# A change to a kernel

A Trainium2 kernel in raw Bass. Each change is traced through the code before it is run; then its result is given, and at the end why.

## The inputs

The reference program's inputs, by name, type and shape:

~~~text
x: float32 [4, 512, 128]
ctx_1024: float32 [4, 77, 128]
itok_BxS_0_1023: int32 [4, 512]
itok_BxS2_0_2047: int32 [4, 77]
mask_Bx1xSxS2_if1: int32 [4, 1, 512, 77]
L0_xattn_W_out: float32 [128, 128]
L0_xattn_b_out: float32 [128]
L0_ffn_W1: float32 [8, 128, 512]
L0_ffn_b1: float32 [8, 512]
L0_ffn_W2: float32 [8, 512, 128]
L0_ffn_b2: float32 [8, 128]
L0_ffn_Wr: float32 [128, 8]
L0_ffn_br: float32 [8]
L1_xattn_W_q: float32 [128, 128]
L1_xattn_b_q: float32 [128]
L1_xattn_W_k: float32 [128, 128]
L1_xattn_b_k: float32 [128]
L1_xattn_W_v: float32 [128, 128]
L1_xattn_b_v: float32 [128]
L1_ffn_router_w: float32 [128, 8]
L1_ffn_router_b: float32 [8]
L1_ffn_sw1: float32 [128, 256]
L1_ffn_sb1: float32 [256]
L1_ffn_sw2: float32 [256, 128]
L1_ffn_sb2: float32 [128]
L1_ffn_rw1: float32 [8, 128, 256]
L1_ffn_rb1: float32 [8, 256]
L1_ffn_rw2: float32 [8, 256, 128]
L1_ffn_rb2: float32 [8, 128]
L2_xattn_q1_w: float32 [128, 128]
L2_xattn_q2_w: float32 [128, 128]
L2_xattn_kv1_w: float32 [256, 128]
L2_xattn_kv2_w: float32 [256, 128]
L2_xattn_proj_w: float32 [128, 128]
L2_xattn_proj_b: float32 [128]
L2_xattn_norm_w: float32 [128]
L2_xattn_lambda_1: float32 [1, 16, 1, 1]
L2_xattn_lambda_2: float32 [1, 16, 1, 1]
L2_ffn_Wg: float32 [128, 8]
L2_ffn_bg: float32 [8]
L2_ffn_W1: float32 [8, 128, 512]
L2_ffn_b1: float32 [8, 512]
L2_ffn_W2: float32 [8, 512, 128]
L2_ffn_b2: float32 [8, 128]
L3_xattn_Wqkv: float32 [384, 128]
L3_xattn_Wout: float32 [128, 128]
L3_xattn_b_out: float32 [128]
L3_xattn_Wgate: float32 [128, 128]
L3_xattn_b_gate: float32 [128]
L3_xattn_gamma: float32 [128]
L3_xattn_beta: float32 [128]
L3_ffn_rms_weight: float32 [128]
L3_ffn_gate_w: float32 [8, 128]
L3_ffn_w1: float32 [8, 448, 128]
L3_ffn_w2: float32 [8, 128, 448]
L3_ffn_w3: float32 [8, 448, 128]
~~~

## The kernel

This version passes the check below. Parts that the changes do not touch are left out, as marked.

~~~python
from contextlib import ExitStack
import numpy as np
import concourse.bass as bass
from concourse import mybir
F32 = mybir.dt.float32
F32R = mybir.dt.float32r
I32 = mybir.dt.int32
U32 = mybir.dt.uint32
ALU = mybir.AluOpType
ACT = mybir.ActivationFunctionType
AX = mybir.AxisListType
P = 128
B, S, K, D = 4, 512, 77, 128
NT = B * S // P
TG = S // P
NG = NT // TG
H, HD = 16, D // 16
RG, HR = 4, 4
E = 8
LN_EPS = 1e-5
RMS_EPS = 1e-6
# ... lines 22 to 26 left out
FIRST_HALF = [TRIO * K * g for g in range(NTRIO)]
SECOND_HALF = [TRIO * K * (g + 1) - BW for g in range(NTRIO - 1)]
BLOCKS = [(g, FIRST_HALF[g], 0) for g in range(4)] + [(g, SECOND_HALF[g], 1) for g in range(4)]
# ... lines 30 to 35 left out
NVB = -(-NBLK // VB)
WIDE = [103, 103, HR * K - 206]
WIDE_AT = [0, 103, 206]
SLOTS = 256
TILES = 2 * B * S // SLOTS + E - 1
ROW = D + 1
# ... lines 42 to 73 left out
def build(nc, x_in, par_in, mask_in, w_in, out, sorted_rows_of, sorted_y):
    ctx = ExitStack()
    def sb(name, shape, dt=F32):
        return ctx.enter_context(nc.sbuf_tensor(name, shape, dt))
    def under(name, widths, skip=()):
        with ExitStack() as freed:
            tensors = []
            for i, n in enumerate(widths):
                if i < len(skip) and skip[i]:
                    freed.enter_context(nc.sbuf_tensor(f"{name}_skip{i}", [P, skip[i]], F32))
                tensors.append(freed.enter_context(nc.sbuf_tensor(f"{name}{i}", [P, n], F32R)))
            return tensors
    def plain_sem(name):
        return ctx.enter_context(nc.semaphore(name))
# ... lines 88 to 93 left out
        def at(self, n):
            return self.base + n
    def sem(name, total=1):
        return Signal(name, total)
    with ctx:
        X = sb("X", [P, NT, D])
# ... lines 100 to 107 left out
        par = sb("par", [P, NPAR])
        score = sb("score", [P, 3, H, K])
# ... lines 110 to 121 stand in the diff
        halves_of = {"L0x": regB[:, NT * K:4096], "L2x": regA[:, 2 * NT * ROW:], "L3x": regB[:, 4 * PACK["L2f"] + 4 * 512:]}
        vaug = sb("vaug", [K, B, HP, VW])
        vwide = sb("vwide", [P, 3, B, RG, 32])
# ... lines 125 to 136 left out
        mx = sb("mx", [P, 3, H])
        rec = sb("rec", [P, 2, HP])
        lam = sb("lam", [P, 1])
        minus_head = sb("minus_head", [P, HR * K], F32R)
        shiftT = sb("shiftT", [P, 512], F32R)
        oc = sb("oc", [P, 2, HP * HD])
        oss = sb("oss", [P, TG])
        osr = sb("osr", [P, TG])
        ocT = sb("ocT", [P, 2, P])
        gin = sb("gin", [P, 2, D])
        gdiff = sb("gdiff", [P, 2, D])
# ... lines 148 to 153 stand in the diff
        rc = free[:, 8 * NT * E:12 * NT * E].rearrange("p (a t e) -> p a t e", a=2, t=2 * NT)
# ... lines 155 to 175 left out
        earlier_sum = sb("earlier_sum", [P, 2, NT + 1, E])
# ... lines 177 to 181 left out
        PS = ctx.enter_context(nc.psum_tensor("PS", [P, 8, 512], F32))
        def pc(name, rows=P):
            at, n = COLUMN[name]
            return par[0:rows, at:at + n]
        ident = pc("ident")
# ... lines 187 to 191 left out
        emptied = {f: plain_sem(f"{f}_rows_emptied") for f in ("L2f", "L3f")}
# ... lines 193 to 195 left out
        a_step = plain_sem("scalar_step")
# ... lines 197 to 200 left out
            def one(self):
                self.n += 1
                return 1
# ... lines 204 to 422 left out
                    .then_inc(kv_first["q_ready"].sem, 1)
            keys_ready = {"L0x": (kv_read, 1), "L1x": (kv_read, 1), "L2x": (kv_read, 2)}.get(tag)
            return dict(parts=parts, pool=pool_ctx if tag == "L3x" else None, tensor_start=tensor_start,
                        vector_values=vector_values, vector_blocks=vector_blocks, vector_low=vector_low, keysT=keysT, kT_ready=keys_ready or (kT_ready, 1),
                        all_read=(kv_read, total))
        def norm_stage(tag, x_ready, twice=False, post=None, before=None):
# ... lines 429 to 550 left out
            def scalar_group(a, g, at=None):
# ... lines 552 to 557 left out
                if upper is not None:
                    nc.scalar.activation(upper[:, cols], src, ACT.Identity,
                                         scale=scale, bias=bias).then_inc(upper_ready.sem, 1)
# ... lines 561 to 567 left out
        def proj_stage(tag, xT_ready, ff):
# ... lines 569 to 571 left out
            q_used = sem("q_rotated" if tag == "L3x" else "q_copied", n * NG)
            q_up = sem("q_upper", {"L1x": 0, "L2x": 2 * NG, "L3x": NG}[tag])
# ... lines 574 to 580 stand in the diff
                    i = n * g + s
                    if i == 0 and tag != "L3x":
# ... lines 583 to 589 stand in the diff
                    nc.tensor.matmul(PS[:, bank(i), :], pc(ws[s]), xnT[:, g * 512:g * 512 + 512],
# ... lines 591 to 594 left out
            if tag == "L1x":
                def scalar_group(a, g):
                    a.wait_ge(q_psum.sem, q_psum.at(g + 1))
                    nc.scalar.activation(qa[:, g * 512:g * 512 + 512], PS[:, bank(g), :], ACT.Identity,
                                         bias=pc("L1x_bq")).then_inc(q_used.sem, 1)
# ... lines 600 to 637 left out
        def key_stage(tag, sets, kv):
            kb = kb_of[tag]
            key_halves = halves_of[tag][:, 0:2 * sets * B * K].rearrange("p (s u n) -> p s u n", s=sets, u=2)
            kb_ready = sem("kb_ready", 4 * sets)
# ... lines 642 to 646 left out
            def pool_key_halves(p, st):
# ... lines 648 to 652 left out
                for s in range(sets):
# ... lines 654 to 660 left out
                    nc.gpsimd.tensor_tensor(low, src, up, ALU.subtract).then_inc(p_step, st.one())
                p.wait_ge(p_step, st.n)
            def pool_spread(p, part):
                for s in range(sets):
                    for i in range(2):
                        spread_keys(p, part, (1, B)[part], s, i)
            def pool_keys(p, st):
                pool_key_halves(p, st)
# ... lines 669 to 675 stand in the diff
            scale = float(HD) ** -0.5
            kb = kb_of[tag]
# ... lines 678 to 690 stand in the diff
            att_ready = sem("attended", B)
            sq_ready = sem("squares", B)
            ss_psum = sem("square_sums", B)
            ss_read = sem("square_sums_read", B)
            rms_ready = sem("rms", B)
            y_psum = sem("wide_y", B)
            x_done = sem("x_done", NT)
            cleared = sem("maxima_rows_cleared", 1)
            constants = sem("wide_constants", 1)
            biased = sem("x_biased", NG)
            def pairs(i, ps):
                return [("max", 8 * i + p) for p in ps] if i < passes else []
            def finished(i):
                return i // 2 - 1 if i >= 2 and i % 2 == 0 else None
# ... lines 705 to 788 stand in the diff
                                         start=k == 0, stop=k == 2)
# ... lines 790 to 795 left out
                    last.then_inc(sums_psum.sem, 1)
# ... lines 797 to 815 stand in the diff
                        square_sums(n)
                    elif kind == "y":
                        project(n)
                    elif kind == "rows":
                        route["tensor_rows"](pe, n, bank_of(use))
                    elif kind == "logits":
                        route["tensor_logits"](pe, n, bank_of(use))
                    else:
# ... lines 824 to 854 stand in the diff
                    i, p = divmod(u, 8)
# ... lines 856 to 877 stand in the diff
                    quotient = (w_first, w_second)[s]
                    nc.vector.tensor_tensor(w_check, PS[:, 7, :], w_rec, ALU.mult).then_inc(v_step, st.one())
                    if s == 0:
                        ins = nc.vector.tensor_tensor(quotient, PS[:, 6, :], w_rec, ALU.mult)
                    else:
                        ins = nc.vector.scalar_tensor_tensor(quotient, PS[:, 6, :], lam[:, 0:1], w_rec, ALU.mult, ALU.mult)
                    ins.then_inc(sums_used.sem, 1)
                    v.wait_ge(v_step, st.n)
                def correct(i):
# ... lines 887 to 896 left out
                    nc.vector.tensor_tensor(w_att, w_second, w_first, ALU.subtract).then_inc(att_ready.sem, 1)
                    v.wait_ge(att_ready.sem, att_ready.at(b + 1))
                    nc.vector.tensor_tensor(w_sq, w_att, w_att, ALU.mult).then_inc(sq_ready.sem, 1)
                def mean_squares(b):
# ... lines 901 to 954 stand in the diff
                        a.wait_ge(sums_used.sem, sums_used.at(i))
                    nc.scalar.activation(w_ln, PS[:, 7, :], ACT.Ln).then_inc(a_step, st.one())
                    a.wait_ge(a_step, st.n)
                    nc.scalar.activation(w_rec, w_ln, ACT.Exp, scale=-1.0).then_inc(rec_ready.sem, 1)
                nc.scalar.preload_act_table_set("natural_log_exp_and_others")
                lead["scalar_group"](a, 3)
# ... lines 961 to 969 stand in the diff
                    if route["due"]("rows", n) is not None:
                        route["scalar_rows"](a, route["due"]("rows", n), bank_of(("rows", route["due"]("rows", n))))
            def pool_early(p, st):
                p.wait_ge(par_in_2, 16)
                ky["whole"](p, st)
                nc.gpsimd.memset(max_rows, 0.0).then_inc(cleared.sem, 1)
                nc.gpsimd.tensor_copy(minus_head[:, :], pc("minus_head")).then_inc(p_step, st.one())
                nc.gpsimd.tensor_scalar(pc("L2x_wo"), pc("L2x_wo"), pc("L2x_norm"), None, ALU.mult).then_inc(p_step, st.one())
                p.wait_ge(p_step, st.n)
                p.sem_inc(constants.sem, 1)
            def pool(p, st):
                def power(b):
                    p.wait_ge(ss_read.sem, ss_read.at(b + 1))
                    if b:
                        p.wait_ge(x_done.sem, x_done.at(TG * b))
                    nc.gpsimd.tensor_tensor(osr[:, :], oss[:, :], mhalf[:, 0:TG], ALU.pow).then_inc(rms_ready.sem, 1)
# ... lines 986 to 989 left out
                for b in range(B):
                    power(b)
                    if b < B - 1:
# ... lines 993 to 999 stand in the diff
            units = NT
            scale = {"L0x": float(D) ** -0.5, "L3x": 1.0}[tag]
            ky = key_stage(tag, sets, kv)
            kb_ready = ky["ready"]
# ... lines 1004 to 1007 left out
            exp_ready = sem("exp", units)
# ... lines 1009 to 1018 left out
            x_done = sem("x_done", NT)
# ... lines 1020 to 1051 left out
            def bank_of(use):
                return 4 + turn_of[use] % 2
# ... lines 1054 to 1089 left out
                            last = nc.tensor.transpose(PS[0:BW, bank_of(("exps", 3 * u + i)), (j % 4) * P:(j % 4) * P + P],
                                                       exps_of(u)[:, first:first + BW], ident)
# ... lines 1092 to 1119 left out
                    nc.tensor.matmul(y, pc("ones"), pc(f"{tag}_bias"), start=True, stop=False)
# ... lines 1121 to 1176 left out
                def maxima(u, between=None):
                    t = tile_of(u)
                    v.wait_ge(scores_ready.sem, scores_ready.at(u + 1))
                    ps = PS[:, 0:RG, 0:HR * K].rearrange("p r (h k) -> p r h k", h=HR)
                    dst = score[:, u % 3, :, :]
                    dst4 = dst.rearrange("p (r h) k -> p r h k", r=RG)
                    m = mx[:, u % 3, :]
                    if tag == "L0x":
                        other, op = bound[:, t, :], ALU.min
                    else:
                        other, op = pc("tbias")[:, (t % TG) * K:(t % TG) * K + K], ALU.add
                    nc.vector.tensor_tensor(dst4, ps, other.unsqueeze(1).unsqueeze(1).to_broadcast([P, RG, HR, K]), op)\
                        .then_inc(scores_used.sem, 1)
                    if between:
                        between()
                    v.wait_ge(scores_used.sem, scores_used.at(u + 1))
                    nc.vector.tensor_reduce(m, dst, AX.X, ALU.max).then_inc(to_shift.sem, 1)
# ... lines 1194 to 1257 left out
                def exps(u):
                    a.wait_ge(shifted.sem, shifted.at(u + 1))
                    nc.scalar.activation(score[:, u % 3, :, :], score[:, u % 3, :, :], ACT.Exp, scale=scale)\
                        .then_inc(exp_ready.sem, 1)
# ... lines 1262 to 1335 left out
            x_done = sem("x_done", NT)
# ... lines 1337 to 1402 left out
                def exps(b):
                    a.wait_ge(shifted.sem, shifted.at(b + 1))
                    nc.scalar.activation(score[:, b % 2, 0:TG, :], score[:, b % 2, 0:TG, :], ACT.Exp,
                                         scale=float(D) ** -0.5).then_inc(exp_ready.sem, 1)
# ... lines 1407 to 1433 left out
        def route_stage(tag, xT_ready):
            logits_psum = sem("logits", NG)
# ... lines 1436 to 1462 left out
                        nc.tensor.matmul(PS[:, 7, i * P:i * P + P], pc("before"), oh, start=True, stop=True)
                        last = nc.tensor.matmul(PS[:, 7, (2 + i) * P:(3 + i) * P], pc("ones"), oh, start=True, stop=True)
# ... lines 1465 to 1614 left out
            def vector_first(v):
                for g in range(NG):
                    xs = X[:, TG * g:TG * g + TG, :]
                    if tag == "L3f":
                        other = xn[:, TG * g:TG * g + TG, :]
                    else:
                        v.wait_ge(b2_psum.sem, b2_psum.at(g + 1))
                        other = PS[:, 6 + g % 2, :].rearrange("p (t d) -> p t d", d=D)
                    nc.vector.tensor_tensor(xs, xs, other, ALU.add).then_inc(x_first.sem, 1)
            return dict(tensor=tensor, tensor_counts=tensor_counts, tensor_b2=tensor_b2, vector=vector,
                        vector_first=vector_first, scalar=scalar, scalar_b2=scalar_b2, pool_clear=pool_clear, w_ready=w_ready, x_first=x_first,
                        logits=logits_psum)
        def values(ap, engine, most, waiter, ready):
            waiter.wait_ge(ready.sem, ready.at(1))
            return nc.values_load_multi_w_load_instructions(ap, engines=[engine], min_val=0, max_val=most)[1]
        def sparse_route(tag, x_ready):
# ... lines 1631 to 1636 stand in the diff
                            choose=(18, 24), second=(19, 25), ranks=(20, 26), place=(21,)),
                "L3f": dict(statistics=(6, 10, 14, 18), apply=(7, 11, 15), logits=(8, 12, 16), read=(9, 13, 17),
# ... lines 1639 to 1647 left out
            rows_ready = sem("rows_normalised", NT)
            rows_psum = sem("rows_psum", len(groups))
            rows_read = sem("rows_read", len(groups))
            logits_psum = sem("logits", len(groups))
            logits_read = sem("logits_read", len(groups))
            oh_ready = sem("onehots", len(parts))
            ranks_psum = sem("ranks", len(parts))
# ... lines 1655 to 1669 left out
            def tensor_rows(pe, g, bank):
                t0, t1 = groups[g]
                pe.wait_ge(rows_ready.sem, rows_ready.at(t1))
                for t in range(t0, t1):
                    last = nc.tensor.transpose(PS[:, bank, (t - t0) * P:(t - t0 + 1) * P], rows[:, 0, t, 0:D], ident)
                last.then_inc(rows_psum.sem, 1)
            def tensor_logits(pe, g, bank):
                t0, t1 = groups[g]
                pe.wait_ge(rows_read.sem, rows_read.at(g + 1))
                for t in range(t0, t1):
                    last = nc.tensor.matmul(PS[:, bank, (t - t0) * E:(t - t0 + 1) * E], xnT[:, t * P:t * P + P], pc(f"{tag}_wr"),
                                            start=True, stop=True)
                last.then_inc(logits_psum.sem, 1)
            def tensor_ranks(pe, part, bank):
                ranks_bank[part] = bank
                t0, t1 = parts[part]
                n = (t1 - t0) * E
                pe.wait_ge(oh_ready.sem, oh_ready.at(part + 1))
                place = PS[:, bank, 0:2 * n]
                nc.tensor.matmul(place, pc("before"), onehots[:, :, t0:t1, :], start=True, stop=False)
                nc.tensor.matmul(place, pc("ones"), earlier_sum[:, :, t0:t1, :], start=False, stop=False)
                nc.tensor.matmul(place[:, 0:n], pc("ones"), earlier_sum[:, 1, t0:t1, :], start=False, stop=False)
                last = nc.tensor.matmul(place[:, n:2 * n], pc("ones"), earlier_sum[:, 0, t0 + 1:t1 + 1, :], start=False, stop=True)
                if tag == "L2f":
                    within = PS[:, bank, 2 * n:4 * n]
                    nc.tensor.matmul(within, pc("before"), onehots[:, :, t0:t1, :], start=True, stop=False)
                    last = nc.tensor.matmul(within, pc("ones"), earlier_sum[:, :, t0:t1, :], start=False, stop=True)
                last.then_inc(ranks_psum.sem, 1)
            def scalar_rows(a, g, bank):
                a.wait_ge(rows_psum.sem, rows_psum.at(g + 1))
                scale = pc("L3f_rms") if tag == "L3f" else 1.0
                t0, t1 = groups[g]
                c = slice(t0, t1)
                nc.scalar.activation(xnT[:, t0 * P:t1 * P], PS[:, bank, 0:(t1 - t0) * P], ACT.Copy, scale=scale).then_inc(rows_read.sem, 1)
                nc.scalar.activation(rows[:, 1, c, 0:D], rows[:, 0, c, 0:D], ACT.Copy).then_inc(second_ready.sem, 1)
# ... lines 1705 to 1723 left out
                    nc.vector.tensor_scalar(rows[:, 0, t, 0:D], X[:, t, :], mv[:, t, 0:1], rstd[:, 1 if tag == "L3f" else 0, t:t + 1],
                                            ALU.subtract, ALU.mult).then_inc(rows_ready.sem, 1)
            def read_logits(v, st, g, bank):
                v.wait_ge(logits_psum.sem, logits_psum.at(g + 1))
                t0, t1 = groups[g]
                lg = logits_of[:, t0:t1, :]
                psum = PS[:, bank, 0:(t1 - t0) * E].rearrange("p (t e) -> p t e", e=E)
                if tag == "L3f":
                    nc.vector.tensor_copy(lg, psum).then_inc(logits_read.sem, 1)
                else:
                    nc.vector.tensor_tensor(lg, psum, pc(f"{tag}_br").unsqueeze(1).to_broadcast([P, t1 - t0, E]), ALU.add)\
                        .then_inc(logits_read.sem, 1)
# ... lines 1736 to 1867 left out
            def pool_tail(p):
                pool_scatter(p, 0, range(0, 4))
# ... lines 1870 to 1895 stand in the diff
                nc.vector.tensor_tensor(n_rows, counts[:, 4, 0:E], total[:, 1, :], ALU.add).then_inc(v_step, st.one())
                v.wait_ge(v_step, st.n)
                pairs = compared[:, 0:E * E].rearrange("p (e k) -> p e k", e=E)
# ... lines 1899 to 1901 left out
                nc.vector.tensor_reduce(n_tiles, pairs, AX.X, ALU.add).then_inc(v_step, st.one())
# ... lines 1903 to 1957 left out
        def sparse_stage(tag, ro, kv=None, after_nm=None, keys=None):
# ... lines 1959 to 2228 left out
        def ffn_stage(tag, nm, ro, kv=None, after_nm=None):
# ... lines 2230 to 2448 left out
        stages.append(dict(vector=constants_vector, pool=constants_pool))
# ... lines 2450 to 2454 left out
        stages.append(dict(tensor=tensor_start))
        def after(sm, base=0):
# ... lines 2457 to 2459 left out
        def add(st):
            stages.append({k: st.get(k) for k in ("tensor", "vector", "scalar", "pool")})
            return st
        x_ready = loaded
        x_dones = []
        sparse_syncs = []
        for layer in range(4):
# ... lines 2467 to 2514 left out
            else:
# ... lines 2516 to 2571 left out
                else:
# ... lines 2573 to 2580 left out
                    else:
# ... lines 2582 to 2596 left out
                        lead = dict(transpose_group=nm["transpose_group"], project=pj["tensor_group"], lower=pj["vector_group"], scalar_group=pj["scalar_group"])
                        norm_after_ffn["tensor_end"] = tensor_head
                        add(dict(scalar=scalar_head, vector=vector_head, pool=nm["pool"]))
                if layer >= 2:
# ... lines 2601 to 2607 stand in the diff
                        keys.update(whole=at["pool_keys"], halves=at["pool_key_halves"], spread=at["pool_spread"])
                    route_x["ready"] = after(at["x_done"])
# ... lines 2610 to 2614 left out
            kv = kv_stage(f"L{layer + 1}x") if layer < 3 else None
# ... lines 2616 to 2665 left out
    scale = n_out / n_in
    inv = 1.0 / scale
    kernel_scale = max(inv, 1.0)
    at = (np.arange(n_out, dtype=np.float64) + 0.5) * inv - 0.5
    x = np.abs(at[None, :] - np.arange(n_in, dtype=np.float64)[:, None]) / kernel_scale
    w = np.maximum(0.0, 1.0 - x)
    total = w.sum(axis=0, keepdims=True)
# ... lines 2673 to 2681 left out
    half = HD // 2
# ... lines 2683 to 2689 left out
        g, first, half = BLOCKS[j]
        own = first + np.arange(BW)
        own = np.where(own // (TRIO * K) == g, own, -1)
        if half:
            own = np.where(own >= FIRST_HALF[g] + BW, own, -1)
        head = own[:, None] // K
# ... lines 2696 to 2699 left out
    before = np.arange(P)[:, None] < np.arange(P)[None, :]
    head_of = np.arange(HR * K) // K
    minus_head = np.where(np.arange(P)[:, None] % 32 < 2 * HR, -1.0 * (np.arange(P)[:, None] % 32 % HR == head_of[None, :]), 0.0)
    head_cols = np.zeros((P, 3, 32), bool)
    for i, (at, w) in enumerate(zip(WIDE_AT, WIDE)):
        head_cols[0:w, i] = head_of[at:at + w, None] == np.arange(32)[None, :] // HD
    return dict(minus_head=minus_head, head_cols=head_cols.reshape(P, -1), ident=np.eye(P), heads=heads.reshape(P, RG, HR).sum(axis=1), headsc=heads * float(HD) ** -0.5, hmask=hmask, wrap=wrap, before=before, ones=np.ones((P, P)), cos=cos, sin=sin, tbias=tb,
                iota=np.tile(np.arange(E), (P, 1)), thresholds=np.tile(SLOTS * np.arange(E), (P, E)),
                earlier=np.tile((np.arange(E)[None, :] < np.arange(E + 1)[:, None]).reshape(1, -1), (P, 1)),
                tile_number=np.tile(np.arange(TILES), (P, 1)), region_start=np.tile(REGION * np.arange(E), (P, 1)),
                row_ids=np.arange(2 * NT)[None, :] // NT * NT * P + np.arange(2 * NT)[None, :] % NT + NT * np.arange(P)[:, None])
# ... lines 2711 to 2748 left out
    for name, (at, n) in COLUMN.items():
# ... lines 2750 to 2758 left out
        at = 0
# ... lines 2760 to 2784 left out
    sorted_rows_of = {f: nc.dram_tensor(f"{f}_sorted_x", (SORTED, ROW), F32).ap() for f in ("L2f", "L3f")}
# ... lines 2786 to 2791 left out
~~~

## The check

Each version is built for the chip and then run in the instruction-level simulator with its race detector on. The run must end, and the outputs must be finite and agree with the reference within bounds. A version can fail by a data race, a semaphore race, a deadlock, NaN or inf, wrong values, a read of memory that it has not written, or a refusal by the build. The simulator fills memory that was never written with NaN and refuses most reads of bytes that still belong to an earlier tile. The race detector takes semaphore waits and drains, with what follows from them, as order. Queue order serves between TensorE's matmuls and transposes, except in the row-tile case below; on another engine it does not order a compute instruction's write after an earlier compute instruction's read, whatever the distance. It also counts as data races, when nothing orders them, two engines on one PSUM bank and 32-partition quadrant, reads included; two matmuls from different row tiles of one tiling mode into one bank and quadrant; and two Pool instructions in which different Q7 cores both read or both write the same 16 partitions, the cores being counted from each operand's start partition. A wait on an engine's compute instruction covers its earlier compute instructions. Most reads of SBUF or PSUM bytes last written under another tensor's name are refused, padding included.

## Change 1, to the kernel above

~~~diff
--- before.py
+++ after.py
@@ -110,12 +110,21 @@
         hT = sb("hT", [P, 2, 4, 512])
         gact = score[:, 0, :, :].rearrange("p h k -> p (h k)")[:, 0:3 * SLOTS].rearrange("p (a n) -> p a n", a=3)
         kb_3 = under("kb_3", [2 * B * HR * K])[0]
+        q_stack_2, key_stack_1 = under("stack_a", [4 * 512, HR * RG * K], skip=[2 * NT * ROW])
+        key_pieces_a = under("key_pieces_a", [HR * K, HR * K], skip=[2 * NT * ROW + 4 * 512 + RG * HR * K])
         regA = sb("regA", [P, 8192])
         kb_0 = under("kb_0", [2 * B * HR * K], skip=[4096])[0]
         kb_2 = under("kb_2", [8 * H * K])[0]
         w_halves = under("w_halves", [4 * 512], skip=[4096 + 4 * H * K])[0]
         halves_3 = under("halves_3", [8 * 4 * 112], skip=[(2 * NT + 16) * ROW + 8 * D])[0]
         halves_2 = under("halves_2", [4 * 512], skip=[4 * PACK["L2f"]])[0]
+        q_stack_0 = under("q_stack_0", [4 * 512], skip=[2 * B * HR * K])[0]
+        q_stack_1, key_stack_0 = under("stack_b", [4 * 512, RG * HR * K], skip=[6 * B * HR * K])
+        key_piece_b = under("key_piece_b", [HR * K], skip=[2 * B * HR * K + 4 * 512])[0]
+        key_piece_c = under("key_piece_c", [HR * K], skip=[6 * B * HR * K + 4 * 512 + RG * HR * K])[0]
+        q_stacks = [q_stack_0, q_stack_1, q_stack_2]
+        key_stacks = [key_stack_0, key_stack_1]
+        key_stack_2 = [key_piece_b, key_piece_c] + key_pieces_a
         regB = sb("regB", [P, 11264])
         kb_of = {tag: kb[:, :].rearrange("p (s n) -> p s n", s=s)[:, :, 0:2 * B * HR * K].rearrange("p s (u b h k) -> p s u b h k", u=2, h=HR, k=K)
                  for tag, s, kb in (("L0x", 1, kb_0), ("L2x", 2, kb_2), ("L3x", 1, kb_3))}
@@ -148,6 +157,7 @@
         score_flat = score[:, :, :, :].rearrange("p u h k -> p (u h k)")
         max_rows = score_flat[:, 0:4 * P].rearrange("p (j g c) -> p j g c", j=TG, g=RG)
         w_rec, w_first, w_second, w_att, w_sq, w_ln = (score_flat[:, 512 * i:512 * i + 512] for i in range(1, 7))
+        maxima_of = score_flat[:, 7 * 512:7 * 512 + TG * H].rearrange("p (j h) -> p j h", j=TG)
         w_check = sb("w_check", [P, 512])[:, :]
         free = score[:, 1:3, :, :].rearrange("p u h k -> p (u h k)")
         rt = free[:, 0:8 * NT * E].rearrange("p (a t e) -> p a t e", a=8, t=NT)
@@ -574,7 +584,7 @@
             q_sum = sem("q_sum", NG if tag == "L3x" else 0)
             q_ready = sem("q_ready", NG if tag == "L3x" else 0)
             def bank(i):
-                return {"L1x": (2, 3, 6, 7)[i % 4], "L2x": (0, 2, 6, 0)[i // 2 % 4] + i % 2, "L3x": 4 + i % 2}[tag]
+                return {"L1x": (2, 3, 6, 7)[i % 4], "L2x": (0, 2, 6, 6)[i // 2 % 4] + i % 2, "L3x": 4 + i % 2}[tag]
             def tensor_group(pe, g):
                 pe.wait_ge(xT_ready.sem, xT_ready.at(g + 1))
                 for s in range(n):
@@ -583,7 +593,7 @@
                         read, n_read = ff["hidden_read"]
                         pe.wait_ge(read.sem, read.at(n_read))
                     if i >= 4 and tag == "L2x":
-                        need, n_need = (xT_ready, NG) if g == 2 else (q_used, 2)
+                        need, n_need = (xT_ready, NG) if g == 2 else (q_used, 6)
                         pe.wait_ge(need.sem, need.at(n_need))
                     elif i >= 2 and tag == "L3x":
                         pe.wait_ge(q_used.sem, q_used.at(i - 1))
@@ -669,7 +679,7 @@
                 for part in range(2):
                     pool_spread(p, part)
             return dict(ready=kb_ready, whole=pool_keys, halves=pool_key_halves, spread=pool_spread)
-        def wide_stage(tag, q_ready, kv, nm, lead, sums_read, route):
+        def wide_stage(tag, q_ready, kv, nm, lead, frees, route):
             sets = 2
             passes = B * sets
             steps = 3 * passes
@@ -678,13 +688,22 @@
             ky = key_stage(tag, sets, kv)
             kb_ready = ky["ready"]
             q = [(x_up, x_low), (q2_up, q2_low)]
+            def q_stack(i):
+                return q_stacks[i % 3][:, :].rearrange("p (r n) -> p r n", r=RG)
+            def key_stack(i, r):
+                if i % 3 == 2:
+                    return key_stack_2[r][:, :]
+                return key_stacks[i % 3][:, r * HR * K:(r + 1) * HR * K]
+            stack_rows = [sem(f"stack_rows{n}", 16 * 24 * len(range(n, passes, 3))) for n in range(3)]
+            stack_ones = [sem(f"stack_ones{n}", 16 * RG) for n in range(3)]
+            stack_shift = sem("stack_shift", 16 * RG * passes)
             max_psum = sem("maxima_psum", 8 * passes)
             max_read = sem("maxima_read", 8 * passes)
-            rows_ready = sem("maxima_split", TG * passes)
+            rows_ready = sem("maxima_split", passes)
             turn_psum = sem("maxima_turned", passes)
             shift_ready = sem("shift", passes)
-            prod_ready = sem("products", steps)
-            exp_ready = sem("wide_exp", steps)
+            prod_ready = sem("products", 2 * steps)
+            exp_ready = sem("wide_exp", 2 * steps)
             sums_psum = sem("wide_sums", steps)
             rec_ready = sem("wide_reciprocal", passes)
             sums_used = sem("wide_sums_used", passes)
@@ -705,84 +724,106 @@
             def extras(n):
                 i, k = divmod(n, 3)
                 b = finished(i)
-                parts = [[], [], []]
+                parts = [[], [], [], []]
                 if k == 0:
-                    parts[0] += pairs(i + 1, (2,))
-                    parts[1] += pairs(i + 1, (3,))
+                    parts[0] += pairs(i + 1, (3,))
+                    parts[1] += pairs(i + 1, (4,))
+                    parts[3] += pairs(i + 1, (5,))
                 if k == 1:
-                    parts[0] += pairs(i + 1, (4, 5))
-                    parts[1] += pairs(i + 1, (6,))
-                    parts[2] += pairs(i + 1, (7,))
+                    parts[0] += pairs(i + 1, (6,))
+                    parts[1] += pairs(i + 1, (7,))
+                    if i + 1 < passes:
+                        parts[3].append(("turn", i + 1))
                     if b is not None:
-                        parts[2].append(("ss", b))
+                        parts[3].append(("ss", b))
                 if k == 2:
-                    if i + 1 < passes:
-                        parts[0].append(("turn", i + 1))
+                    parts[0] += pairs(i + 2, (0,))
+                    parts[1] += pairs(i + 2, (1,))
                     if b is not None:
-                        parts[0].append(("y", b))
-                    parts[1] += pairs(i + 2, (0,))
-                    parts[2] += pairs(i + 2, (1,))
+                        parts[2].append(("y", b))
+                    parts[3] += pairs(i + 2, (2,))
                 for kind in ("rows", "logits", "ranks"):
                     if route["due"](kind, n) is not None:
                         parts[2].append((kind, route["due"](kind, n)))
                 return parts
-            head = [("max", p) for p in range(8)] + [("turn", 0)] + [("max", 8), ("max", 9)]
-            uses = head + [use for n in range(steps + 3) for part in extras(n) for use in part]
-            banks = {"max": (4, 5), "turn": (4,), "ss": (5,), "y": (5,), "rows": (4,), "logits": (5,), "ranks": (4,)}
-            freed = {"max": (max_read, 1), "turn": (shift_ready, 1), "ss": (ss_read, 1), "y": (x_done, TG),
+            def of_step(n):
+                parts = extras(n)
+                own = [[("prod", 2 * n + h)] if n < steps else [] for h in range(2)]
+                return own[0] + parts[0] + own[1] + parts[1] + parts[2] + parts[3]
+            head = [("max", p) for p in range(8)] + [("turn", 0)] + [("max", 8 + p) for p in range(3)]
+            uses = head + [use for n in range(steps + 3) for use in of_step(n)]
+            freed = {"prod": (exp_ready, 1), "max": (max_read, 1), "turn": (shift_ready, 1), "ss": (ss_read, 1), "y": (x_done, TG),
                      "rows": (route["rows_read"], 1), "logits": (route["logits_read"], 1), "ranks": (route["ranks_read"], 1)}
             def bank_of(use):
-                return banks[use[0]][0]
+                return 2 * (uses.index(use) % 3)
             def wait_for_banks(pe, use):
                 at = uses.index(use)
-                for bank in banks[use[0]]:
-                    before = [other for other in uses[:at] if bank in banks[other[0]]]
-                    if before:
-                        kind, n = before[-1]
-                        free, each = freed[kind]
-                        pe.wait_ge(free.sem, free.at(each * (n + 1)))
+                if at >= 3:
+                    kind, n = uses[at - 3]
+                    free, each = freed[kind]
+                    pe.wait_ge(free.sem, free.at(each * (n + 1)))
+            def loaded_rows(i):
+                return stack_rows[i % 3].sem, stack_rows[i % 3].at(16 * 24 * (i // 3 + 1))
+            def sync(sp):
+                def rows(i):
+                    b, s = divmod(i, sets)
+                    up, low = q[s]
+                    done = stack_rows[i % 3].sem
+                    sp.wait_ge(q_ready.sem, q_ready.at(sets * b + s + 1))
+                    sp.wait_ge(kb_ready.sem, kb_ready.at(2 * sets if b == 0 else 4 * sets))
+                    if i >= 3:
+                        sp.wait_ge(prod_ready.sem, prod_ready.at(6 * (i - 2)))
+                    for m, (half, u_k) in enumerate(((up, 0), (low, 0), (up, 1))):
+                        for r in range(RG):
+                            dims, at = slice(32 * r, 32 * r + 32), slice(32 * m, 32 * m + 32)
+                            sp.dma_start(key_stack(i, r)[at, :], kb[dims, s, u_k, b, :, :].rearrange("p h k -> p (h k)")).then_inc(done, 16)
+                            sp.dma_start(q_stack(i)[at, r, :], half[dims, 512 * b:512 * b + 512]).then_inc(done, 16)
+                def shift_rows(i):
+                    sp.wait_ge(shift_ready.sem, shift_ready.at(i + 1))
+                    for r in range(RG):
+                        sp.dma_start(q_stack(i)[96:96 + 2 * HR, r, :], shiftT[32 * r:32 * r + 2 * HR, :]).then_inc(stack_shift.sem, 16)
+                sp.wait_ge(constants.sem, constants.at(1))
+                for read, n_read in frees:
+                    sp.wait_ge(read.sem, read.at(n_read))
+                rows(0)
+                for n in range(3):
+                    for r in range(RG):
+                        sp.dma_start(key_stack(n, r)[96:96 + 2 * HR, :], minus_head[0:2 * HR, :]).then_inc(stack_ones[n].sem, 16)
+                rows(1)
+                shift_rows(0)
+                for i in range(2, passes + 1):
+                    if i < passes:
+                        rows(i)
+                    shift_rows(i - 1)
             def tensor(pe):
                 def maxima(u):
                     i, p = divmod(u, 8)
-                    (b, s), (j, h) = divmod(i, sets), divmod(p, 2)
-                    t = TG * b + j
-                    pe.wait_ge(q_ready.sem, q_ready.at(sets * b + s + 1))
-                    pe.wait_ge(kb_ready.sem, kb_ready.at(2 * sets if b == 0 else 4 * sets))
-                    up, low = q[s]
-                    for m, (half, u_k) in enumerate(((up, 0), (up, 1), (low, 0))):
-                        for r in (2 * h, 2 * h + 1):
-                            dims = slice(32 * r, 32 * r + 32)
-                            last = nc.tensor.matmul(PS[:, 4 + r % 2, 0:HR * K], half[dims, t * P:t * P + P], kb[dims, s, u_k, b, :, :],
-                                                    start=m == 0, stop=m == 2)
+                    j, h = divmod(p, 2)
+                    pe.wait_ge(*loaded_rows(i))
+                    for r in (2 * h, 2 * h + 1):
+                        last = nc.tensor.matmul(PS[:, bank_of(("max", u)) + r % 2, 0:HR * K], q_stack(i)[0:96, r, j * P:j * P + P],
+                                                key_stack(i, r)[0:96, :], start=True, stop=True)
                     last.then_inc(max_psum.sem, 1)
                 def turn(i):
-                    pe.wait_ge(rows_ready.sem, rows_ready.at(TG * (i + 1)))
+                    pe.wait_ge(rows_ready.sem, rows_ready.at(i + 1))
                     for j in range(TG):
-                        last = nc.tensor.transpose(PS[:, 4, j * P:j * P + P], max_rows[:, j, :, :].rearrange("p g c -> p (g c)"), ident)
+                        last = nc.tensor.transpose(PS[:, bank_of(("turn", i)), j * P:j * P + P], max_rows[:, j, :, :].rearrange("p g c -> p (g c)"), ident)
                     last.then_inc(turn_psum.sem, 1)
-                def products(n):
+                def products(n, h):
                     i, k = divmod(n, 3)
-                    b, s = divmod(i, sets)
-                    up, low = q[s]
-                    w, at, cols = WIDE[k], WIDE_AT[k], slice(512 * b, 512 * b + 512)
-                    if n:
-                        pe.wait_ge(exp_ready.sem, exp_ready.at(n))
-                    for m, (half, u_k) in enumerate(((up, 0), (up, 1), (low, 0))):
-                        for r in range(RG):
-                            dims = slice(32 * r, 32 * r + 32)
-                            nc.tensor.matmul(PS[0:w, r, :], kb[dims, s, u_k, b, :, :].rearrange("p h k -> p (h k)")[:, at:at + w], half[dims, cols],
-                                             start=m == 0, stop=False)
-                    if k == 0:
-                        pe.wait_ge(shift_ready.sem, shift_ready.at(i + 1))
-                    for r in range(RG):
-                        dims = slice(32 * r, 32 * r + 32)
-                        last = nc.tensor.matmul(PS[0:w, r, :], minus_head[dims, at:at + w], shiftT[dims, :], start=False, stop=True)
+                    w, at = WIDE[k], WIDE_AT[k]
+                    if k == 0 and h == 0:
+                        pe.wait_ge(stack_shift.sem, stack_shift.at(16 * RG * (i + 1)))
+                        pe.wait_ge(stack_ones[i % 3].sem, stack_ones[i % 3].at(16 * RG))
+                    for r in (2 * h, 2 * h + 1):
+                        last = nc.tensor.matmul(PS[0:w, bank_of(("prod", 2 * n + h)) + r % 2, :], key_stack(i, r)[0:96 + 2 * HR, at:at + w],
+                                                q_stack(i)[0:96 + 2 * HR, r, :], start=True, stop=True)
                     last.then_inc(prod_ready.sem, 1)
                 def values(n):
                     i, k = divmod(n, 3)
                     if k == 0 and i:
                         pe.wait_ge(sums_used.sem, sums_used.at(i))
-                    pe.wait_ge(exp_ready.sem, exp_ready.at(n + 1))
+                    pe.wait_ge(exp_ready.sem, exp_ready.at(2 * (n + 1)))
                     w = WIDE[k]
                     for r in range(RG):
                         nc.tensor.matmul(PS[32 * r:32 * r + 32, 6, :], vwide[0:w, k, i // sets, r, :], hT[0:w, n % 2, r, :],
@@ -797,19 +838,21 @@
                 def square_sums(b):
                     pe.wait_ge(sq_ready.sem, sq_ready.at(b + 1))
                     for j in range(TG):
-                        last = nc.tensor.matmul(PS[:, 5, j:j + 1], w_sq[:, j * P:j * P + P], pc("ones")[:, 0:1], start=True, stop=True)
+                        last = nc.tensor.matmul(PS[:, bank_of(("ss", b)), j:j + 1], w_sq[:, j * P:j * P + P], pc("ones")[:, 0:1], start=True, stop=True)
                     last.then_inc(ss_psum.sem, 1)
                 def project(b):
                     pe.wait_ge(att_ready.sem, att_ready.at(b + 1))
                     pe.wait_ge(constants.sem, constants.at(1))
                     for j in range(TG):
-                        last = nc.tensor.matmul(PS[:, 5, j * P:j * P + P], w_att[:, j * P:j * P + P], pc("L2x_wo"), start=True, stop=True)
+                        last = nc.tensor.matmul(PS[:, bank_of(("y", b)), j * P:j * P + P], w_att[:, j * P:j * P + P], pc("L2x_wo"), start=True, stop=True)
                     last.then_inc(y_psum.sem, 1)
                 def do(use):
                     kind, n = use
                     wait_for_banks(pe, use)
                     if kind == "max":
                         maxima(n)
+                    elif kind == "prod":
+                        products(*divmod(n, 2))
                     elif kind == "turn":
                         turn(n)
                     elif kind == "ss":
@@ -824,31 +867,30 @@
                         route["tensor_ranks"](pe, n, bank_of(use))
                 read, n_read = kv["all_read"]
                 pe.wait_ge(read.sem, read.at(n_read))
-                read, n_read = sums_read
-                pe.wait_ge(read.sem, read.at(n_read))
+                for read, n_read in frees:
+                    pe.wait_ge(read.sem, read.at(n_read))
+                lead["transpose_group"](pe, 3)
+                lead["project"](pe, 2)
                 for use in head:
+                    if use == ("max", 0):
+                        pe.wait_ge(q_ready.sem, q_ready.at(2 * sets))
                     if use == ("turn", 0):
-                        pe.wait_ge(q_ready.sem, q_ready.at(sets * NG))
-                        pe.wait_ge(constants.sem, constants.at(1))
+                        lead["project"](pe, 3)
                     do(use)
-                    if use == ("max", 1):
-                        lead["transpose_group"](pe, 3)
-                        lead["project"](pe, 2)
-                    if use == ("max", 3):
-                        lead["project"](pe, 3)
                 for n in range(steps + 3):
-                    first, middle, end = extras(n)
-                    if n < steps:
-                        products(n)
-                    for use in first:
-                        do(use)
+                    parts = extras(n)
+                    for h in range(2):
+                        if n < steps:
+                            do(("prod", 2 * n + h))
+                        for use in parts[h]:
+                            do(use)
                     if 0 < n <= steps:
                         values(n - 1)
-                    for use in middle:
+                    for use in parts[2]:
                         do(use)
                     if 0 < n <= steps:
                         sums(n - 1)
-                    for use in end:
+                    for use in parts[3]:
                         do(use)
             def vector(v, st):
                 def maxima(u):
@@ -856,22 +898,23 @@
                     if i >= passes:
                         return
                     j, h = divmod(p, 2)
-                    m = mx[:, (u // 2) % 3, :]
                     v.wait_ge(max_psum.sem, max_psum.at(u + 1))
-                    ps = PS[:, 4:6, 0:HR * K].rearrange("p r (h k) -> p r h k", h=HR)
-                    nc.vector.tensor_reduce(m[:, 8 * h:8 * h + 8].rearrange("p (r h) -> p r h", r=2), ps, AX.X, ALU.max).then_inc(max_read.sem, 1)
-                    if h == 0:
+                    bank = bank_of(("max", u))
+                    ps = PS[:, bank:bank + 2, 0:HR * K].rearrange("p r (h k) -> p r h k", h=HR)
+                    nc.vector.tensor_reduce(maxima_of[:, j, 8 * h:8 * h + 8].rearrange("p (r h) -> p r h", r=2), ps, AX.X, ALU.max)\
+                        .then_inc(max_read.sem, 1)
+                    if p < 7:
                         return
                     v.wait_ge(max_read.sem, max_read.at(u + 1))
                     if i:
                         v.wait_ge(turn_psum.sem, turn_psum.at(i))
-                    elif j == 0:
+                    else:
                         v.wait_ge(cleared.sem, cleared.at(1))
-                    m = m.rearrange("p (g h) -> p g h", g=RG)
-                    up = max_rows[:, j, :, 0:HR]
+                    m = maxima_of.rearrange("p j (g h) -> p j g h", g=RG)
+                    up = max_rows[:, :, :, 0:HR]
                     nc.vector.tensor_copy(up.bitcast(F32R), m).then_inc(v_step, st.one())
                     v.wait_ge(v_step, st.n)
-                    nc.vector.tensor_tensor(max_rows[:, j, :, HR:2 * HR], m, up, ALU.subtract).then_inc(rows_ready.sem, 1)
+                    nc.vector.tensor_tensor(max_rows[:, :, :, HR:2 * HR], m, up, ALU.subtract).then_inc(rows_ready.sem, 1)
                 def divide(i):
                     s = i % sets
                     v.wait_ge(rec_ready.sem, rec_ready.at(i + 1))
@@ -901,54 +944,54 @@
                     v.wait_ge(ss_psum.sem, ss_psum.at(b + 1))
                     if b:
                         v.wait_ge(rms_ready.sem, rms_ready.at(b))
-                    nc.vector.tensor_scalar(oss[:, :], PS[:, 5, 0:TG], 1.0 / D, RMS_EPS, ALU.mult, ALU.add).then_inc(ss_read.sem, 1)
+                    nc.vector.tensor_scalar(oss[:, :], PS[:, bank_of(("ss", b)), 0:TG], 1.0 / D, RMS_EPS, ALU.mult, ALU.add).then_inc(ss_read.sem, 1)
                 def finish(b):
                     v.wait_ge(biased.sem, biased.at(b + 1))
                     v.wait_ge(rms_ready.sem, rms_ready.at(b + 1))
                     v.wait_ge(y_psum.sem, y_psum.at(b + 1))
                     for j in range(TG):
                         t = TG * b + j
-                        nc.vector.scalar_tensor_tensor(X[:, t, :], PS[:, 5, j * P:j * P + P], osr[:, j:j + 1], X[:, t, :], ALU.mult, ALU.add)\
+                        nc.vector.scalar_tensor_tensor(X[:, t, :], PS[:, bank_of(("y", b)), j * P:j * P + P], osr[:, j:j + 1], X[:, t, :], ALU.mult, ALU.add)\
                             .then_inc(x_done.sem, 1)
-                for p in range(10):
+                for p in range(11):
                     maxima(p)
-                    if p in (1, 3, 5):
-                        lead["lower"](v, p // 2 + 1)
+                    if p in (1, 5, 7):
+                        lead["lower"](v, (1, 5, 7).index(p) + 1)
                 for n in range(steps + 3):
                     i, k = divmod(n, 3)
                     b = finished(i)
                     route["vector_step_first"](v, st, n, bank_of)
                     if k == 0:
-                        maxima(8 * (i + 1) + 2)
-                        maxima(8 * (i + 1) + 3)
+                        for p in (3, 4, 5):
+                            maxima(8 * (i + 1) + p)
                     if k == 1:
-                        maxima(8 * (i + 1) + 4)
+                        maxima(8 * (i + 1) + 6)
+                        maxima(8 * (i + 1) + 7)
                         if i:
                             divide(i - 1)
-                        maxima(8 * (i + 1) + 5)
-                        if i:
                             correct(i - 1)
-                        maxima(8 * (i + 1) + 6)
-                        maxima(8 * (i + 1) + 7)
                         if b is not None:
                             mean_squares(b)
                     if k == 2:
+                        maxima(8 * (i + 2))
+                        maxima(8 * (i + 2) + 1)
                         if b is not None:
                             finish(b)
-                        maxima(8 * (i + 2))
-                        maxima(8 * (i + 2) + 1)
+                        maxima(8 * (i + 2) + 2)
                     route["vector_step"](v, st, n)
             def scalar(a, st):
                 def exps(n, h):
                     w = WIDE[n % 3]
-                    a.wait_ge(prod_ready.sem, prod_ready.at(n + 1))
+                    a.wait_ge(prod_ready.sem, prod_ready.at(2 * n + h + 1))
                     if n >= 2:
                         a.wait_ge(sums_psum.sem, sums_psum.at(n - 1))
-                    ins = nc.scalar.activation(hT[0:w, n % 2, 2 * h:2 * h + 2, :], PS[0:w, 2 * h:2 * h + 2, :], ACT.Exp, scale=scale)
-                    ins.then_inc(*((exp_ready.sem, 1) if h else (a_step, st.one())))
+                    bank = bank_of(("prod", 2 * n + h))
+                    nc.scalar.activation(hT[0:w, n % 2, 2 * h:2 * h + 2, :], PS[0:w, bank:bank + 2, :], ACT.Exp, scale=scale).then_inc(exp_ready.sem, 1)
                 def shift(i):
                     a.wait_ge(turn_psum.sem, turn_psum.at(i + 1))
-                    nc.scalar.activation(shiftT[:, :], PS[:, 4, :], ACT.Copy).then_inc(shift_ready.sem, 1)
+                    if i:
+                        a.wait_ge(stack_shift.sem, stack_shift.at(16 * RG * i))
+                    nc.scalar.activation(shiftT[:, :], PS[:, bank_of(("turn", i)), :], ACT.Copy).then_inc(shift_ready.sem, 1)
                 def reciprocal(i):
                     a.wait_ge(sums_psum.sem, sums_psum.at(3 * (i + 1)))
                     if i:
@@ -961,9 +1004,9 @@
                 shift(0)
                 for n in range(steps + 3):
                     if n < steps:
-                        exps(n, 0)
                         if n % 3 == 2 and n // 3 + 1 < passes:
                             shift(n // 3 + 1)
+                        exps(n, 0)
                         exps(n, 1)
                     if n % 3 == 0 and 0 < n <= steps:
                         reciprocal(n // 3 - 1)
@@ -993,7 +1036,7 @@
                         route["pool_power"](p, b)
                     if b == B - 2:
                         route["pool_scatter"](p, 0, range(4 * TG))
-            return dict(tensor=tensor, vector=vector, scalar=scalar, pool=pool, pool_early=pool_early, x_done=x_done)
+            return dict(tensor=tensor, vector=vector, scalar=scalar, pool=pool, pool_early=pool_early, sync=sync, x_done=x_done)
         def attention_stage(tag, q_ready, q_per, kv, after_nm, route=None, plain_ready=None, own=None):
             kb = kb_of[tag]
             sets = 1
@@ -1631,6 +1674,7 @@
             groups = [(0, 4), (4, 8), (8, 12), (12, 16)]
             parts = [(0, 8), (8, 12), (12, 16)]
             late = len(groups) - 1
+            late_banks = {"L2f": (6, 7, 6, 7), "L3f": (0, 1, 2, 3)}[tag]
             last_part = len(parts) - 1
             step_of = {
                 "L2f": dict(statistics=(8, 14, 20, 26), apply=(9, 15, 21), rows=(10, 16, 22), logits=(11, 17, 23), read=(12, 18, 24),
@@ -1870,26 +1914,26 @@
                 pool_power(p, 2)
                 pool_scatter(p, 0, range(4, 16))
             def late_tensor(pe):
-                tensor_rows(pe, late, 0)
-                tensor_logits(pe, late, 1)
-                tensor_ranks(pe, last_part, 2)
-                nc.tensor.matmul(PS[:, 3, 0:2 * E], pc("ones"), earlier_sum[:, :, NT, :], start=True, stop=True)\
+                tensor_rows(pe, late, late_banks[0])
+                tensor_logits(pe, late, late_banks[1])
+                tensor_ranks(pe, last_part, late_banks[2])
+                nc.tensor.matmul(PS[:, late_banks[3], 0:2 * E], pc("ones"), earlier_sum[:, :, NT, :], start=True, stop=True)\
                     .then_inc(totals_psum.sem, 1)
             def late_scalar(a, st):
-                scalar_rows(a, late, 0)
+                scalar_rows(a, late, late_banks[0])
                 a.wait_ge(gap_ready.sem, gap_ready.at(1))
                 nc.scalar.activation(gate[:, 2, :], gate[:, 2, :], ACT.Exp).then_inc(exp_ready.sem, 1)
             def late_vector(v, st):
                 apply(v, st, late)
                 if tag == "L2f":
                     place(v, st, last_part - 1, ranks_bank[last_part - 1])
-                read_logits(v, st, late, 1)
+                read_logits(v, st, late, late_banks[1])
                 choose(v, st, last_part)
                 choose_second(v, st, last_part)
                 nc.vector.tensor_tensor(gate[:, 2, :], top[:, 1, :], top[:, 0, :], ALU.subtract).then_inc(gap_ready.sem, 1)
-                place(v, st, last_part, 2)
+                place(v, st, last_part, late_banks[2])
                 v.wait_ge(totals_psum.sem, totals_psum.at(1))
-                total = PS[:, 3, 0:2 * E].rearrange("p (a e) -> p a e", a=2)
+                total = PS[:, late_banks[3], 0:2 * E].rearrange("p (a e) -> p a e", a=2)
                 n_rows, n_tiles, gap, start = counts[:, 0, 0:E], counts[:, 1, 0:E], counts[:, 2, 0:E], counts[:, 3, :]
                 nc.vector.tensor_copy(counts[:, 4, 0:E], total[:, 0, :]).then_inc(v_step, st.one())
                 v.wait_ge(v_step, st.n)
@@ -2601,7 +2645,8 @@
                     route_x = {}
                     route = sparse_route(f"L{layer}f", lambda v, t, r=route_x: r["ready"](v, t))
                     if layer == 2:
-                        at = add(wide_stage(tag, pj["ready"], kv, nm, lead, ff["sums_read"], route))
+                        at = add(wide_stage(tag, pj["ready"], kv, nm, lead, [ff["hidden_read"], ff["sums_read"]], route))
+                        sparse_syncs.append(at["sync"])
                         keys.update(early=at["pool_early"])
                     else:
                         at = add(attention_stage(tag, pj["ready"], pj["per"], kv, next_norm, route, nm["plain_ready"], own))
~~~

### Trace

1. The hunks in order.
 - Allocation: `q_stacks`, `key_stacks` and `key_stack_2` are placed under regA and regB.
 - `maxima_of` goes into `score_flat` 3584..3648.
 - `proj_stage`: for L2x, project group 3 moves from banks 0/1 to banks 6/7, and its wait goes from `q_used` 2 to `q_used` 6.
 - `wide_stage`: new stack semaphores, with `prod_ready` and `exp_ready` doubled. `rows_ready` becomes one per pass.
 - `extras` has four parts, and a three-pair bank rotation covers PSUM banks 0 to 5. A `sync` body of DMAs fills the stacks.
 - Tensor body: maxima and products are stacked matmuls, and the head order and its waits change.
 - Vector body: the maxima order changes, and `lead["lower"]` moves from after p = 1, 3, 5 to after p = 1, 5, 7.
 - Scalar body: `exps` per half, `shift` with a wait on `stack_shift`.
 - Route: `late_banks` is (6, 7, 6, 7) for L2f and (0, 1, 2, 3) for L3f.
 - Stage list: `frees` holds two signals, and `sync` is appended to `sparse_syncs`.

2. Placement. 2*NT*ROW = 4128.
 - In regA, q_stack_2 is 4128..6176, key_stack_1 is 6176..7408, and the two pieces end below 8192.
 - In regB, kb_2 has stride 4928 per set and uses 0..2464 and 4928..7392. q_stack_0 is 2464..4512 and key_piece_b ends at 4820, inside the first gap. q_stack_1 is 7392..9440, key_stack_0 ends at 10672, and key_piece_c ends at 10980, below 11264.
 - These tensors add no space, since they lie under existing regions.

3. Could q_stack_2 overwrite key halves that are still being spread? `halves_of["L2x"]` starts at regA 4128 and takes 2·2·4·77 = 1232 columns, so it overlaps q_stack_2 at 4128..5360. `rows(2)` has b = 1 and waits `kb_ready.at(2 * sets if b == 0 else 4 * sets)`, that is 8. `pool_spread` runs 2·2 spreads per part and 8 in all, so the full count stands behind that wait. The body of `spread_keys` is left out.

4. Stack counts. Each `rows(i)` issues 3·4·2 = 24 DMAs at 16 each, matching `16 * 24 * (i // 3 + 1)`. Reuse at i = 3 waits `prod_ready` 6, which is all six half-steps of pass 0. At i = 7 it waits 30, which is pass 4. Stack rows 0..96 plus 8 shift rows give a contraction of 104, within 128 partitions. The matmul slices start at partition 0. The operands are F32R tensors, and the outputs are 308 or 512 columns, within one bank.

5. Could `maxima_of` be overwritten while its reader runs? It is written for pass 1 by max 8. In the head, max 8 follows `("turn", 0)`, and `turn` waits `rows_ready.at(i + 1)`, the increment of the last reader. Vector then waits `max_psum` 9, which comes later on the PE, so the chain holds. In the steady state, turn i+1 is in `parts[3]` of k = 1 and max 0 of pass i+2 comes at k = 2, the same order.

6. Bank rotation. In the head, max 0 takes banks 0/1, max 1 takes 2/3, max 2 takes 4/5, and max 3 takes 0/1 after `max_read` 1. The index-minus-3 rule guards each pair inside the stage. The first three uses carry no such wait, so earlier tenants must be drained by other lines. Project group 0 used banks 0/1 and group 1 used 2/3. The line meant to drain them is `if use == ("max", 0): pe.wait_ge(q_ready.sem, q_ready.at(2 * sets))`, a wait for 4, or two groups of two.

7. Who brings `q_ready` to 4? The stage takes `pj["ready"]`, and the old maxima waited `q_ready.at(sets * b + s + 1)` before reading both `up` and `low`. For that to order the read of `low`, the count must follow the write of `low`. The lead dict has `lower=pj["vector_group"]`, a Vector routine, and the wide Vector body calls it for groups 1, 2 and 3. Project's `q_used` total is `n * NG` = 8 for L2x, and the new wait of 6 for group 3 likewise means that three groups have been consumed. The body of `vector_group` is left out. Nothing printed lets group 1's low halves be finished before `lead["lower"](v, 1)`.

8. Run the two queues by hand.
 - PE: `transpose_group(3)`, `project(2)`, then the wait for `q_ready` 4, then max 0, max 1, and so on.
 - Vector: `maxima(0)` begins with `v.wait_ge(max_psum.sem, max_psum.at(u + 1))`, that is 1. `maxima(1)` waits for 2. Only then, at p = 1, does `lead["lower"](v, (1, 5, 7).index(p) + 1)` call group 1.
 - `max_psum` 1 comes from PE max 0, which is behind `q_ready` 4. With group 0 lowered by the earlier head, `q_ready` stands at 2.
 - So PE waits for Vector's lower(1), and Vector waits for PE's max 0. In the old code max 0 needed only `q_ready` 1, and `q_ready` 8 was asked for only before turn 0.

9. Could another engine supply the count? Scalar runs `lead["scalar_group"](a, 3)`, so groups 0..2 of the upper halves come earlier. An uppers-only count could reach 4, but it would leave the old matmul on `low` unordered against Vector's write, which the race detector would have refused. Could the earlier Vector head have lowered group 1 already? The old loop called `lower(v, p // 2 + 1)` for p = 1, 3, 5, that is groups 1, 2, 3, so group 1 belongs to this stage. The cycle stands.

10. The later lead calls. Lower(2) after p = 5 gives `q_used` 6, which project(3) before turn 0 can meet, because PE issues max 0..7 first. Scalar group 3 then needs project(3), and lower(3) after p = 7 needs it too. `maxima(7)` raises `rows_ready` before lower(3), so no second cycle appears there. Only the wait ahead of max 0 closes on itself.

11. Remaining hunks.
 - `exps(n, h)` waits `prod_ready` 2n+h+1, and products in banks two or three uses back wait on `exp_ready` for the matching half, so the counts agree.
 - `shift(i)` waits `stack_shift` 64·i before rewriting `shiftT`, and the DMAs of pass i-1 raise it, so reuse is ordered.
 - Late route banks 6/7 for L2f: rows in 6, logits in 7, ranks in 6 and totals in 7. The totals matmul reaches bank 7 without a printed wait on the Vector read of the logits. However, `tensor_ranks` first waits `oh_ready` for the last part, which `choose_second` would raise after `read_logits`; `choose_second` itself is left out.
 - Whether the weights for L2f land on regB or regA before the stacks are drained rests on omitted lines.

12. Weighing. The cycle in step 8 depends on no schedule: the waits are on two in-order queues and the missing increment sits behind one of them. It is met before any product runs, so a race in the later stages would not be reached. The one uncertainty is the omitted body of `vector_group`. The forecast is a deadlock between TensorE at max 0 and VectorE at its first maxima.

Verdict before the run: it deadlocks (chance of passing: 9 in 100).

### Result

The version was refused by the build.

~~~text
ValueError: only gpsimd can initiate dmas that cast (dtypes that differ, or float32r to float32r), but attempted to cast in_=AP(tensor=SBTensorHandle(name='kb_20', shape=VecI64([128, 9856]), dtype=dt.float32r, base_partition=0, manual_sbuf_range=None, manual_base_name=None, donated_from=None), offset=0, ap=[[9856, 32], [1, 308]], const_val=None, runtime_checks=(), dep_tracking_offset=None) to out=AP(tensor=SBTensorHandle(name='stack_b1', shape=VecI64([128, 1232]), dtype=dt.float32r, base_partition=0, manual_sbuf_range=None, manual_base_name=None, donated_from=None), offset=0, ap=[[1232, 32], [1, 308]], const_val=None, runtime_checks=(), dep_tracking_offset=None)
  line 2686, in _: sync_program(sp, ff["x_done"], x_dones, sparse_syncs)
  line 256, in sync_program: tiles_sync(sp)
  line 788, in sync: rows(0)
  line 779, in rows: sp.dma_start(key_stack(i, r)[at, :], kb[dims, s, u_k, b, :, :].rearrange("p h k -> p (h k)")).then_inc(done, 16)
~~~

## Trying a fix

The build refuses the first `sp.dma_start` of `rows(0)`: `in_` is `kb_20`, `out` is `stack_b1`, both float32r, each 32 partitions of 308 columns. Row strides are 9856 and 1232. The message counts float32r to float32r as a cast, which only gpsimd may start. `under` makes the stacks F32R, and change 1 fills them from the sync queue. The key, shift and `minus_head` copies name F32R on both sides; the query copy has an F32R destination. All four need an uncast view. Bitcasting both sides to F32 moves the same bytes and leaves the matmuls F32R; a move to gpsimd would burden Pool instead. Step 8's cycle, a separate fault, likely remains: PE's max 0 wants `q_ready` 4, while `lower(1)` stands behind `maxima(1)`. It is cured by calling `lower(1)` first.

~~~diff
--- before.py
+++ after.py
@@ -777,10 +777,10 @@
                         for r in range(RG):
                             dims, at = slice(32 * r, 32 * r + 32), slice(32 * m, 32 * m + 32)
-                            sp.dma_start(key_stack(i, r)[at, :], kb[dims, s, u_k, b, :, :].rearrange("p h k -> p (h k)")).then_inc(done, 16)
-                            sp.dma_start(q_stack(i)[at, r, :], half[dims, 512 * b:512 * b + 512]).then_inc(done, 16)
+                            sp.dma_start(key_stack(i, r)[at, :].bitcast(F32), kb[dims, s, u_k, b, :, :].rearrange("p h k -> p (h k)").bitcast(F32)).then_inc(done, 16)
+                            sp.dma_start(q_stack(i)[at, r, :].bitcast(F32), half[dims, 512 * b:512 * b + 512].bitcast(F32)).then_inc(done, 16)
                 def shift_rows(i):
                     sp.wait_ge(shift_ready.sem, shift_ready.at(i + 1))
                     for r in range(RG):
-                        sp.dma_start(q_stack(i)[96:96 + 2 * HR, r, :], shiftT[32 * r:32 * r + 2 * HR, :]).then_inc(stack_shift.sem, 16)
+                        sp.dma_start(q_stack(i)[96:96 + 2 * HR, r, :].bitcast(F32), shiftT[32 * r:32 * r + 2 * HR, :].bitcast(F32)).then_inc(stack_shift.sem, 16)
                 sp.wait_ge(constants.sem, constants.at(1))
                 for read, n_read in frees:
@@ -789,5 +789,5 @@
                 for n in range(3):
                     for r in range(RG):
-                        sp.dma_start(key_stack(n, r)[96:96 + 2 * HR, :], minus_head[0:2 * HR, :]).then_inc(stack_ones[n].sem, 16)
+                        sp.dma_start(key_stack(n, r)[96:96 + 2 * HR, :].bitcast(F32), minus_head[0:2 * HR, :].bitcast(F32)).then_inc(stack_ones[n].sem, 16)
                 rows(1)
                 shift_rows(0)
@@ -954,8 +954,9 @@
                         nc.vector.scalar_tensor_tensor(X[:, t, :], PS[:, bank_of(("y", b)), j * P:j * P + P], osr[:, j:j + 1], X[:, t, :], ALU.mult, ALU.add)\
                             .then_inc(x_done.sem, 1)
+                lead["lower"](v, 1)
                 for p in range(11):
                     maxima(p)
-                    if p in (1, 5, 7):
-                        lead["lower"](v, (1, 5, 7).index(p) + 1)
+                    if p in (5, 7):
+                        lead["lower"](v, (5, 7).index(p) + 2)
                 for n in range(steps + 3):
                     i, k = divmod(n, 3)
~~~

With F32 named on both sides, no stack copy casts, and element size, strides and semaphore counts stay as they were. Group 1 was projected before this stage, so `lower(1)` can likely run before the first maxima and bring `q_ready` to 4. The risks are a build rule that an F32R matmul operand must be written as F32R, and races over bytes that the stacks share with `w_halves` and other tensors under regA and regB. Those leave the outcome open. Chance of passing: 45 in 100.

The patched version passed the check.

The run confirms that all four F32 copies build and that the patch's three hunks together pass; the patched version was not run on a chip. For the check, the bitcasts cure the refusal and keep the stacked matmuls. No run tested the bitcasts without the `lower(1)` hunk, so the deadlock is unproven; that hunk rests on left-out `vector_group` and head lines, and gives up lowering group 1 after the first two maxima.

## Why change 1 failed

The rule is a build rule on the issuing queue, and it is applied as the instruction is created, ahead of any wait. The Trainium skill's DMA page gives its ground: a float32r source is read as float32, so a float32r destination always casts, and a cast during DMA is for GpSimd (SWDGE) only.

The kernel before the change had none of these copies. Its matmuls read `half[dims, ...]`, `kb[dims, ...]`, `minus_head[dims, ...]` and `shiftT[dims, :]` in place, as 32-row operands, so no DMA had to carry float32r into a stack.

On a chip. The build refuses this version, so no program exists and nothing reaches a chip.

The trace in hindsight. Step 4 counted these DMAs (24 at 16 each) and remarked "The operands are F32R tensors", but used that only for the matmuls; it did not ask whether SP may issue copies into a float32r tensor. The printed `under`, with `[P, n], F32R`, beside `sp.dma_start(key_stack(i, r)[at, :], ...)` would have shown the refusal.

Steps 7 to 10 and 12 forecast a deadlock, which no run reached. The patched version calls `lead["lower"](v, 1)` ahead of the loop and so does not have the cycle; its pass agrees with the trace's reading but does not prove it, since `vector_group` is not printed and the bitcasts were not run without that call. Step 12's ranking erred: a refused instruction comes before any wait is met, so the body of `vector_group` was not "the one uncertainty".

Step 11's "two or three uses back" is inexact: `wait_for_banks` looks only at the use three back, of whatever kind it is. The regB addresses of step 2 and the DMA counts of step 4 recount correctly.

To carry over. When a change adds DMAs issued from SP or ACT, check the dtype of both ends. Dtypes that differ make the copy a cast, and so does a float32r destination, even from a float32r source; only GpSimd may issue a cast. Where only the bytes have to move, a float32 view of both ends makes it a plain copy, as in the patched version.
